# A change to a kernel

A Trainium2 kernel in raw Bass. Each change is traced through the code before it is run; then its result is given, and at the end why.

## The inputs

The reference program's inputs, by name, type and shape:

~~~text
x: float32 [2, 1024, 256]
ctx_1024: float32 [2, 154, 256]
g_xattn: float32 [4]
g_ffn: float32 [4]
L0_xattn_Wq: float32 [256, 256]
L0_xattn_Wk: float32 [256, 256]
L0_xattn_Wv: float32 [256, 256]
L0_xattn_gru_wih: float32 [768, 256]
L0_xattn_gru_whh: float32 [768, 256]
L0_xattn_gru_bih: float32 [768]
L0_xattn_gru_bhh: float32 [768]
L0_xattn_slot_norm_w: float32 [256]
L0_xattn_input_norm_w: float32 [256]
L0_ffn_packed_weight: int32 [16384]
L0_ffn_weight_scale: float32 [1]
L0_ffn_bias: float32 [256]
L1_xattn_wq: float32 [256, 256]
L1_xattn_bq: float32 [256]
L1_xattn_wk: float32 [256, 256]
L1_xattn_bk: float32 [256]
L1_xattn_wv: float32 [256, 256]
L1_xattn_bv: float32 [256]
L1_xattn_wo: float32 [256, 256]
L1_xattn_bo: float32 [256]
L1_ffn_weight: float32 [256, 256]
L1_ffn_aux_weight1: float32 [256, 256]
L1_ffn_aux_weight2: float32 [256, 256]
L1_ffn_bias: float32 [256]
L2_xattn_Wq: float32 [256, 256]
L2_xattn_bq: float32 [256]
L2_xattn_Wk: float32 [256, 256]
L2_xattn_bk: float32 [256]
L2_xattn_Wv: float32 [256, 256]
L2_xattn_bv: float32 [256]
L2_xattn_Wo: float32 [256, 256]
L2_xattn_bo: float32 [256]
L2_ffn_Wr: float32 [8, 256]
L2_ffn_br: float32 [8]
L2_ffn_W1: float32 [8, 1024, 256]
L2_ffn_b1: float32 [8, 1024]
L2_ffn_W2: float32 [8, 256, 1024]
L2_ffn_b2: float32 [8, 256]
L3_xattn_Wq: float32 [256, 256]
L3_xattn_bq: float32 [256]
L3_xattn_Wk: float32 [256, 256]
L3_xattn_bk: float32 [256]
L3_xattn_Wv: float32 [256, 256]
L3_xattn_bv: float32 [256]
L3_ffn_router_w: float32 [32, 256]
L3_ffn_router_bias: float32 [32]
L3_ffn_gate_w: float32 [32, 128, 256]
L3_ffn_up_w: float32 [32, 128, 256]
L3_ffn_down_w: float32 [32, 256, 128]
L3_ffn_sgate_w: float32 [512, 256]
L3_ffn_sup_w: float32 [512, 256]
L3_ffn_sdown_w: float32 [256, 512]
~~~

## The kernel

This version passes the check below. Parts that the changes do not touch are left out, as marked.

~~~python
import itertools
from contextlib import ExitStack
import concourse.bass as bass
from concourse import mybir
F32 = mybir.dt.float32
BF16 = mybir.dt.bfloat16
I32 = mybir.dt.int32
U32 = mybir.dt.uint32
ALU = mybir.AluOpType
ACT = mybir.ActivationFunctionType
AX = mybir.AxisListType
P = 128
B, S, D, M = 2, 1024, 256, 154
C = D // P
T = B * S // P
GT = 4
GN = GT * P
G = T // GT
# ... lines 19 to 22 left out
ITERS = 3
H, HD = 16, 16
# ... lines 25 to 30 stand in the diff
ROUND = 1.5 * 2 ** 23
LN_EPS, RMS_EPS = 1e-5, 1e-6
RSQRT_MAGIC = 0x5F3759DF
NEWTON = 3
class Chain:
    def __init__(self, eng, sem, per_turn=0, turn=0):
        self.eng, self.sem, self.n = eng, sem, 0
        self.base, self.per_turn = turn * per_turn, per_turn
    def step(self, ins):
        ins.then_inc(self.sem, 1)
        self.n += 1
    def settle(self, n=None):
        self.eng.wait_ge(self.sem, self.base + (self.n if n is None else n))
    def close(self):
        assert self.n == self.per_turn, (self.n, self.per_turn)
class Series:
    def __init__(self, sem, totals):
        self.sem, self.base, n = sem, {}, 0
# ... lines 49 to 51 left out
    def at(self, stage, n):
        return self.sem, self.base[stage] + n
class Alternate:
    def __init__(self, even, odd):
        self.series = even, odd
    def of(self, stage):
        return self.series[stage % 2].sem
    def at(self, stage, n):
        return self.series[stage % 2].at(stage, n)
def weight(ap):
    return ap.rearrange("(c p) n -> p c n", p=P)
def build(nc, d, out, last_stage):
    ctx = ExitStack()
    with ctx:
        def sb(name, shape, dt=F32):
            return ctx.enter_context(nc.sbuf_tensor(name, shape, dt))
        def sem(name):
            return ctx.enter_context(nc.semaphore(name))
        def series(name, totals):
            return Series(sem(name), totals)
        psum = ctx.enter_context(nc.psum_tensor("psum", [P, 8, 512], F32))
        bank = [psum[:, i] for i in range(8)]
        x_tok = sb("x_tok", [P, T, D])
        ident = sb("ident", [P, P])
        ones = sb("ones", [P, P])
        ctxT = sb("ctxT", [P, C, BM])
        tanh_g = sb("tanh_g", [P, 8])
        arena = sb("arena", [P, 32768])
        used = [0]
        def carve(cols, *shape, at=None):
            if at is None:
                at = used[0]
# ... lines 84 to 90 stand in the diff
        meanvar = sb("meanvar", [P, 2, GT, 2])
        add_row = sb("add_row", [P, 5, D])
        ident_bf = sb("ident_bf", [P, P], BF16)
        scrap = sb("scrap", [P, 64])
# ... lines 95 to 98 left out
        nwt = sb("nwt", [P, 2, 3, T])
# ... lines 100 to 162 left out
        shift_ln = sb("shift_ln", [P, G, GT])
# ... lines 164 to 192 left out
        probs6T = carve(2 * GN).rearrange("p (u n) -> p u n", u=2)
        probs6R = carve(2 * GN).rearrange("p (u n) -> p u n", u=2)
# ... lines 195 to 204 left out
        tanh_s = xq[:].rearrange("p u n -> p (u n)").bitcast(F32).rearrange("p (u n) -> p u n", u=2)
        xnT_more = arena[:, 28672:28672 + 1024].rearrange("p (c n) -> p c n", c=C)
# ... lines 207 to 214 stand in the diff
        qhidT = arena[:, 30720:31744].rearrange("p (u n) -> p u n", u=2)
        gathered7 = arena[:, 0:T * K4 * D].rearrange("p (t k d) -> p t k d", t=T, k=K4)
        before = sb("before", [P, P], BF16)
        upto = sb("upto", [P, 2, 32], BF16)
# ... lines 219 to 225 stand in the diff
            at = [0]
            def part(cols, dt=F32):
# ... lines 228 to 230 left out
            route[s_] = dict(
                E=E_, K=K_, NT=NT_,
                logits=part(T * E_).rearrange("p (t e) -> p t e", t=T),
                top=part(T * 8).rearrange("p (t k) -> p t k", k=8),
                index=part(T * 8, U32).rearrange("p (t k) -> p t k", k=8),
# ... lines 236 to 240 left out
                picked=part(T * E_).rearrange("p (t e) -> p t e", t=T),
                slot=part(T * K_).rearrange("p (t k) -> p t k", k=K_),
                slot_i=part(T * K_, I32).rearrange("p (t k) -> p t k", k=K_),
                start=part(2 * E_),
                share=part(T * K_).rearrange("p (t k) -> p t k", k=K_) if K_ > 1 else None,
                total=part(2 * T) if K_ > 1 else None,
                count=part(4),
                count_i=part(2, I32),
                tiles_b=part(P // 2, BF16),
                passed=part(NT_ // 2, BF16),
                expert=part(NT_, I32) if s_ == 7 else sb(f"expert{s_}", [1, NT_], I32)[:],
# ... lines 252 to 257 stand in the diff
                            ("query", 1, 1)))
            for k in range(16):
# ... lines 260 to 263 left out
            for n in range(SLOTS):
                yield from slot(n)
            n = SLOTS - 1
            yield from (("back", n, 0), ("back", n, 1), ("project", n, 0), ("project", n, 1))
        def slot(n):
# ... lines 269 to 279 left out
            def settle(*op):
                return [op] if settled is not None else []
# ... lines 282 to 331 left out
        ring, emptied_by = {}, []
# ... lines 333 to 350 left out
        xq_ready = sem("xq_ready")
# ... lines 352 to 369 left out
        zeroed = sem("zeroed")
# ... lines 371 to 374 left out
        ranks_done, count_done, tiles_ready, start_done, slots_ready, passed_ready, expert_done, expert_ready = (
            series(k, {s: 1 for s in (5, 7)}) for k in (
# ... lines 377 to 382 stand in the diff
        hpre_copied, h_act = sem("hpre_copied"), sem("h_act")
        gathered5_in = [sem(f"gathered5_in{g}") for g in range(G)]
        (shares_shifted, shares_exp, shared_hid, shared_done, shared_added, shared_down, shared_tanh, qtanh_ready,
         qgate_ready, qhid_ready, qhidT_ready, w7_loaded) = (
# ... lines 387 to 393 stand in the diff
        scored6, scores_read6, max_ready6, exp_ready6, turned6, main_copied6, rest_copied6, pv_done6 = (
            sem(k) for k in ("scored6", "scores_read6", "max_ready6", "exp_ready6", "turned6", "main_copied6",
# ... lines 396 to 426 left out
        gate_done = {k: sem(f"gate_{k}_done") for k in ("hn", "r", "z", "xn")}
        gate_read = {k: sem(f"gate_{k}_read") for k in ("hn", "r", "z", "xn")}
        cand_ready = sem("cand_ready")
        slotsT_ready = sem("slotsT_ready")
# ... lines 431 to 438 stand in the diff
            pool.memset(ones_bf[:], 1.0).then_inc(route_consts, 1)
            pool.iota(iota_e[:], [[1, 32]], base=0, channel_multiplier=0,
                      allow_small_or_imprecise_dtypes=True).then_inc(route_consts, 1)
            pool.iota(iota_n[:], [[1, 96]], base=0, channel_multiplier=0,
                      allow_small_or_imprecise_dtypes=True).then_inc(route_consts, 1)
            pool.wait_ge(route_consts, 2)
            pool.affine_select(before[:], ones_bf[:], [[1, P]], ALU.is_gt, 0.0, base=0,
                               channel_multiplier=-1).then_inc(route_consts, 1)
            pool.affine_select(upto[:, 0], ones_bf[:, 0:32], [[1, 32]], ALU.is_gt, 0.0, base=0,
                               channel_multiplier=-1).then_inc(route_consts, 1)
            pool.affine_select(upto[:, 1], ones_bf[:, 0:32], [[1, 32]], ALU.is_ge, 0.0, base=0,
                               channel_multiplier=-1).then_inc(route_consts, 1)
# ... lines 451 to 486 left out
        def route_scalar(act, s):
            for g in range(G):
                if g >= 2 and s == 5:
                    act.wait_ge(*logits_done.at(s, g - 1))
                elif g >= 2:
                    act.wait_ge(*x_done.at(6, G))
                copy_turned(act, s, g, place(s, g))
        def route_vector(dve, ch, s, br):
# ... lines 495 to 497 left out
            for g in range(G):
                ts_ = slice(g * GT, (g + 1) * GT)
                dve.wait_ge(*logits_done.at(s, g + 1))
                dve.tensor_tensor(r["logits"][:, ts_], bank[2 + g % 2][:, 0:GT * E].rearrange("p (t e) -> p t e", t=GT),
                                  br.unsqueeze(1).broadcast_to([P, GT, E]), ALU.add).then_inc(logits_read.sem, 1)
# ... lines 503 to 547 left out
                ch.step(dve.tensor_tensor(r["picked"], r["hot"][:, :, k], r["place"], ALU.mult))
                ch.settle()
                ch.step(dve.tensor_reduce(r["slot"][:, :, k], r["picked"], AX.X, ALU.add))
                ch.settle()
            dve.tensor_copy(r["slot_i"], r["slot"]).then_inc(slots_ready.sem, 1)
# ... lines 553 to 562 left out
            dve.tensor_copy(r["expert"][0:1, 0:names.shape[1]], names).then_inc(expert_ready.sem, 1)
        def scatter_gpsimd(pool, s, xs):
# ... lines 565 to 574 stand in the diff
            ch.step(dve.tensor_tensor(share, top, top[:, :, 0:1].broadcast_to([P, T, K4]), ALU.subtract))
            ch.settle()
            dve.tensor_copy(total[:, T:T + 1], gain(7)).then_inc(shares_shifted, 1)
            dve.wait_ge(shares_exp, 1)
            ch.step(dve.tensor_reduce(total[:, 0:T], share, AX.X, ALU.add))
            ch.settle()
            ch.step(dve.reciprocal(total[:, 0:T], total[:, 0:T]))
            ch.settle()
# ... lines 583 to 588 stand in the diff
                if k >= 2:
                    pe.wait_ge(shared_hid, k - 1)
                for j, w in enumerate((sgate, sup)):
# ... lines 592 to 613 left out
        def shared_scalar(act, groups):
            if groups[0] == 0:
                act.wait_ge(shares_shifted, 1)
                act.activation(route[7]["share"], route[7]["share"], ACT.Exp).then_inc(shares_exp, 1)
            for k in range(4 * groups[0], 4 * groups[-1] + 4):
                act.wait_ge(shared_done, k + 1)
                act.activation(tanh_s[:, k % 2], bank[2 * (k % 2)], ACT.Tanh, scale=0.5).then_inc(shared_tanh, 1)
        def shared_vector(dve, ch, groups):
            def add(g):
                for half in range(2):
                    dve.wait_ge(shared_down, 2 * g + half + 1)
                    t0 = g * GT + 2 * half
                    xs = x_tok[:, t0:t0 + 2].rearrange("p t d -> p (t d)")
                    dve.scalar_tensor_tensor(xs, bank[6 + half], gain(7), xs, ALU.mult, ALU.add).then_inc(shared_added, 1)
# ... lines 628 to 638 left out
            add(groups[-1])
        def quads_sync(sp):
# ... lines 641 to 666 stand in the diff
                word = pe.value_load(ex[0:1, bass.ds(q, 1)], min_val=0, max_val=E4 ** 4 - 1)
                return [(word >> (5 * t)) & (E4 - 1) for t in range(4)]
            def turn_in(u, turn):
                pe.wait_ge(*in_loaded[u].at(7, 16 * turn + 16))
                for c in range(C):
                    for t in range(4):
                        ins = pe.transpose(bank[c][:, t * P:(t + 1) * P], qin[:, u, t, c * P:(c + 1) * P], ident[:])
                    ins.then_inc(in_turned.sem, 1)
            def hidden(q, u, experts):
                pe.wait_ge(*inT_ready.at(7, 2 * q + 2))
                for t, e in enumerate(experts):
                    for c in range(C):
                        ins = pe.matmul(bank[2 + t // 2][:, (t % 2) * 2 * F4:(t % 2 + 1) * 2 * F4],
                                        qinT[:, u, c, t * P:(t + 1) * P],
# ... lines 681 to 688 left out
            def output(q, u, experts, first=False):
                if not first:
                    pe.wait_ge(*out_ready.at(7, q))
# ... lines 692 to 696 left out
            def step(q, u, turn, first=False):
                now, ahead = experts_of(q), experts_of(q + 1)
                hidden(q + 1, 1 - u, ahead)
                turn_in(u, turn)
                output(q, u, now, first)
                turn_hidden(q + 1, 1 - u)
# ... lines 703 to 718 left out
        def quads_scalar(act):
            def copy_in(q, u):
                for c in range(C):
                    act.wait_ge(*in_turned.at(7, 2 * q + c + 1))
                    act.activation(qinT[:, u, c], bank[c], ACT.Copy).then_inc(inT_ready.sem, 1)
            def tanh_gate(q, u):
                act.wait_ge(*hidden_done.at(7, q + 1))
                gate = psum[:, 2:4].rearrange("p b (t w n) -> p (b t) w n", t=2, w=2)[:, :, 0]
                act.activation(qtanh[:, u], gate, ACT.Tanh, scale=0.5).then_inc(qtanh_ready, 1)
# ... lines 728 to 734 left out
            with act.Fori(0, NQ // 2 - 1) as j:
# ... lines 736 to 739 left out
            tanh_gate(NQ - 1, 1)
            copy_hidden(NQ - 1, 1)
        def quads_vector(dve):
            up = psum[:, 2:4].rearrange("p b (t w n) -> p (b t) w n", t=2, w=2)[:, :, 1]
            gate = psum[:, 2:4].rearrange("p b (t w n) -> p (b t) w n", t=2, w=2)[:, :, 0]
            def hidden(q, u):
                dve.wait_ge(qtanh_ready, q + 1)
# ... lines 747 to 795 stand in the diff
            def store(i, u):
                sp.dma_start(ys5[bass.ds(i * P, P), :], yout[:, u]).then_inc(stored[u].sem, 16)
            sp.wait_ge(*scattered.at(5, T * 16))
            load(0, 0)
            load(1, 1)
            def step(q, u, first=False):
                sp.wait_ge(*in_turned.at(5, q + 1))
                load(q + 2, u)
                if not first:
                    sp.wait_ge(*out_ready.at(5, q))
                    store(q - 1, 1 - u)
            step(0, 0, first=True)
# ... lines 808 to 811 left out
            for q in range(NT2 - 3, NT2):
                sp.wait_ge(*out_ready.at(5, q + 1))
                store(q, q % 2)
        def expert_tiles_tensor(pe):
            ex = route[5]["expert"]
            def turn_in(u, turn):
                pe.wait_ge(*in_loaded[u].at(5, 16 * turn + 16))
# ... lines 819 to 848 left out
            def step(i, u, turn):
                now, ahead = expert_of(i), expert_of(i + 1)
                hidden(i + 1, 1 - u, ahead)
                turn_in(u, turn)
                output(i, u, now)
                turn_hidden(i + 1, 1 - u)
# ... lines 855 to 890 left out
        def expert_tiles_vector(dve):
            ex = route[5]["expert"]
            def copy_hidden(i, u):
                dve.wait_ge(*hidden_done.at(5, i + 1))
                dve.tensor_copy(hpre[:, u], psum[:, 2:4].rearrange("p b n -> p (b n)")).then_inc(hpre_copied, 1)
            def copy_out(i, u):
                e = dve.value_load(ex[0:1, bass.ds(i, 1)], min_val=0, max_val=E2 - 1)
                dve.wait_ge(*out_done.at(5, i + 1))
                dve.tensor_tensor(yout[:, u], bank[6 + u][:, 0:D], b2row[:, bass.ds(e * D, D)], ALU.add).then_inc(out_ready.sem, 1)
            dve.wait_ge(w5_loaded, 4 * 16)
            dve.wait_ge(*expert_ready.at(5, 1))
            dve.wait_ge(*scattered.at(5, T * 16))
            def steps(j):
                copy_hidden(2 * j + 1, 1)
                dve.wait_ge(*stored[0].at(5, 16 * j))
# ... lines 906 to 974 left out
        def single_context_vector(dve, ch):
            dve.wait_ge(w6_loaded, 4 * 16)
            for k in range(3):
                dve.tensor_reduce(max6[:, k:k + 1], w6[:, k].rearrange("p c n -> p (c n)"), AX.X, ALU.max,
                                  apply_absolute_value=True).then_inc(max_found, 1)
# ... lines 980 to 1065 left out
        def single_vector(dve, ch):
# ... lines 1067 to 1080 left out
            def finish(g):
# ... lines 1082 to 1095 left out
                for t in range(GT):
                    dve.wait_ge(pv_done6, 2 * g + t // 2 + 1)
                    xs = x_tok[:, g * GT + t]
                    ins = dve.scalar_tensor_tensor(xs, bank[6 + t // 2][:, (t % 2) * D:(t % 2 + 1) * D], col6[:, u, 3, t:t + 1],
                                                   xs, ALU.mult, ALU.add)
                    if t == GT - 1:
                        ins.then_inc(x_done.of(6), 1)
# ... lines 1103 to 1135 left out
        def layer_norm_parts(dve, ch, s, g):
# ... lines 1137 to 1142 left out
            for t in range(GT):
                ch.step(dve.bn_aggr(meanvar[:, u, t], stats[:, u, t]))
# ... lines 1145 to 1148 left out
            ch.step(dve.tensor_scalar(v, meanvar[:, u, :, 1], LN_EPS, None, ALU.add))
# ... lines 1150 to 1153 left out
            if s in (3, 4):
                dve.scalar_tensor_tensor(shift_ln[:, g], meanvar[:, u, :, 0], -1.0, y, ALU.mult, ALU.mult)
                dve.tensor_copy(scale_ln[:, g], y).then_inc(ln_ready[s], 1)
# ... lines 1157 to 1163 stand in the diff
                k = ch.n
                yield True
# ... lines 1166 to 1169 left out
        def run(parts, between=()):
# ... lines 1171 to 1189 left out
        def slot_iterations_gpsimd(pool):
            pool.wait_ge(*xnT_ready.at(0, G * C))
            pool.sem_inc(h_ready, 8)
            def squares(turn, q, first=False):
                pool.wait_ge(h_ready, turn * 8 + 2 * q + 2)
                if not first:
                    pool.wait_ge(ms_ready, turn * G + q - 1)
# ... lines 1197 to 1211 left out
        def mha_rows_gpsimd(pool, l):
# ... lines 1213 to 1217 left out
            pool.tensor_tensor(row, row, gain(2 + 2 * l).broadcast_to([P, D]), ALU.mult).then_inc(cvec_ready.sem, 1)
# ... lines 1219 to 1249 left out
        def add_row_gpsimd(pool, s, k, g):
            pool.wait_ge(*xn_ready.at(s, g + 1))
            xs = x_tok[:, g * GT:(g + 1) * GT]
            pool.tensor_tensor(xs, xs, add_row[:, k].unsqueeze(1).broadcast_to([P, GT, D]), ALU.add).then_inc(row_added.sem, 1)
# ... lines 1254 to 1452 left out
        def mha_tensor(pe):
# ... lines 1454 to 1459 left out
            def turn(n, c):
# ... lines 1461 to 1607 left out
        def slot_iterations_scalar(act):
            act.wait_ge(c_rms, 2)
            with act.Fori(0, ITERS) as it:
# ... lines 1611 to 1619 left out
                def gates(q, o):
                    j = 2 * q + o
                    for k, dst, bias, fn in (("hn", gate_u, 5, ACT.Identity), ("r", gate_r, 0, ACT.Tanh),
# ... lines 1623 to 1626 left out
                        act.activation(dst[:, o], bank[dict(hn=4, r=5, z=6)[k]][:], fn, bias=bsum[:, bias, o:o + 1],
                                       scale=0.5).then_inc(gate_read[k], 1)
                def candidate(q, o):
                    j = 2 * q + o
                    act.wait_ge(gate_read["xn"], it * 8 + j + 1)
                    act.activation(cand[:, o], cand[:, o], ACT.Tanh, bias=vec0[:, BIH + 2, o:o + 1]).then_inc(cand_ready, 1)
# ... lines 1633 to 1645 left out
        def ternary_scalar(act):
            for g in range(G):
                if g >= 2:
                    act.wait_ge(*project_ready.at(1, g - 1))
                for c in range(C):
                    act.wait_ge(*turned.at(1, g * C + c + 1))
                    act.activation(qT[:, g % 2, c, 0:GN], bank[c].bitcast(BF16)[:, 0:GN], ACT.Copy).then_inc(xnT_ready.sem, 1)
        def mha_constants_scalar(act):
            act.wait_ge(*x_done.at(0, G))
            act.wait_ge(masks_made, 2)
            act.wait_ge(consts_made, 1)
            act.activation(neg_bf.rearrange("p t (j q) -> p (t j) q", j=4)[:, :, 12:],
                           ones[:, 0:20].unsqueeze(1).broadcast_to([P, 4 * GT, 20]), ACT.Copy, scale=0.0).then_inc(ctx_made, 1)
            rests = ctxR.rearrange("p c b (q m) -> p (c b q) m", q=4)
            act.activation(rests[:, :, MR:], ones[:, 0:32 - MR].unsqueeze(1).broadcast_to([P, 4 * C * B, 32 - MR]), ACT.Copy,
                           scale=0.0)
# ... lines 1662 to 1683 left out
            act.activation(vals.rearrange("p l b r j n -> p (l b r j) n")[:, :, HD:],
                           ones[:, 0:HD].unsqueeze(1).broadcast_to([P, 32 * B, HD]), ACT.Copy).then_inc(ctx_made, 1)
            act.wait_ge(ctx_made, 4)
        def mha_context_scalar(act, l, part):
            k0, k1, v0, v1 = (bank[k] for k in ((2, 3, 4, 5) if l == 0 else (0, 1, 2, 3)))
            if part == 0:
                for o, src in enumerate((k0, k1)):
                    act.wait_ge(*context_done.at(l, o + 1))
                    for b in range(B):
                        for h in range(2):
                            ins = act.activation(keys[:, l, o, b, h, 0:M], src[:, b * M:(b + 1) * M], ACT.Identity,
                                                 bias=kbias[:, l, o, h:h + 1], scale=mask16[:, h:h + 1])
# ... lines 1696 to 1711 left out
        def mha_scalar(act):
# ... lines 1713 to 1715 left out
            def turn(n, c):
                src = filled(("turn", n, c))
                act.activation(xnT[:, 0, c], src, ACT.Copy).then_inc(ring_emptied["scalar"], 1)
            def query(n, o):
                src = filled(("query", n, o))
                act.activation(qhT[:, n % 3, o], src, ACT.Identity,
                               bias=vmha[:, n // G, 0, o:o + 1]).then_inc(ring_emptied["scalar"], 1)
            def shift(n):
                src = filled(("shift", n))
                act.activation(negT[:, n % 2], src.bitcast(BF16)[:, 0:GN], ACT.Copy).then_inc(ring_emptied["scalar"], 1)
            def weigh(n, r):
                act.wait_ge(weigh_done, weighed_at[n, r] + 1)
                act.activation(e_rest if r == 4 else e_head[:, r % 2], psum[:, 0:4], ACT.Exp,
                               scale=HD ** -0.5).then_inc(weighed, 1)
# ... lines 1730 to 1739 left out
                act.wait_ge(*emptied(("tri", g, 1)))
                act.activation(tri_out[:, g % 2], tri_out[:, g % 2], ACT.Tanh).then_inc(tri_tanh, 1)
# ... lines 1742 to 1748 stand in the diff
                if op[0] == "context":
                    mha_context_scalar(act, *op[1:])
                elif op[0] not in ("most", "untangle", "project", "tri", "settle", "rests"):
                    dict(turn=turn, query=query, shift=shift, weigh=weigh, values=values, back=back, tri_turn=tri_turn,
# ... lines 1753 to 1775 left out
        def slot_iterations_vector(dve):
            steps = sem("slot_steps")
            with dve.Fori(0, ITERS) as it:
                ch = Chain(dve, steps, SLOT_STEPS, it)
                def diagonal(q, col, j):
                    if j >= 2:
                        dve.wait_ge(spread_ready, it * 8 + j - 1)
                    dve.tensor_tensor(diag[:, q % 2].rearrange("p (t n) -> p t n", t=GT),
                                      ident[:].unsqueeze(1).broadcast_to([P, GT, P]),
                                      col.unsqueeze(2).broadcast_to([P, GT, P]), ALU.mult).then_inc(diag_ready, 1)
# ... lines 1786 to 1829 left out
                def argument(q, o):
# ... lines 1831 to 1834 left out
                    dve.wait_ge(gate_done["xn"], it * 8 + j + 1)
                    dve.tensor_tensor(cand[:, o], bank[7][:], gate_u[:, o], ALU.add).then_inc(gate_read["xn"], 1)
                def new_slots(q, o):
# ... lines 1838 to 1841 left out
                    dve.wait_ge(gate_done["xn"], it * 8 + 2 * q + 2)
# ... lines 1843 to 1876 left out
                dve.wait_ge(unpacked_ready, k + 1)
                dve.tensor_scalar(tern[:, :, k * 64:(k + 1) * 64], unpacked[:], -1.0, None, ALU.add).then_inc(tern_ready, 1)
# ... lines 1879 to 1885 stand in the diff
            ch.step(dve.tensor_scalar(top, top, 1e-5, None, ALU.max))
            k = ch.n
            yield
            ch.settle(k)
            ch.step(dve.reciprocal(scale, top))
# ... lines 1891 to 1893 left out
            ch.step(dve.tensor_scalar(scale, scale, 127.0, None, ALU.mult))
            ch.step(dve.tensor_scalar(back, top, wscale[:], 1.0 / 127.0, ALU.mult, ALU.mult))
            k = ch.n
            yield
# ... lines 1898 to 1915 stand in the diff
                for k in (2 * g, 2 * g + 1):
                    dve.wait_ge(slotsT_ready, k + 1)
                    xs = x_tok[:, 2 * k:2 * k + 2].rearrange("p t d -> p (t d)")
                    ins = dve.scalar_tensor_tensor(xs, bank[k], gain(0), xs, ALU.mult, ALU.add)
                    if k % 2:
                        ins.then_inc(x_done.of(0), 1)
# ... lines 1922 to 1929 left out
        def next_norm_parts(dve, ch, s, g):
            if s < last_stage:
                dve.wait_ge(*x_done.at(s, g + 1))
                yield from layer_norm_parts(dve, ch, s + 1, g)
        def ternary_vector(dve, ch):
            def finish(g):
                dve.wait_ge(*project_ready.at(1, g + 1))
                dve.wait_ge(*row_added.at(1, g + 1))
                for t in range(GT):
                    xs = x_tok[:, g * GT + t]
                    ins = dve.scalar_tensor_tensor(xs, bank[4 + 2 * (g % 2) + t // 2][:, (t % 2) * D:(t % 2 + 1) * D],
                                                   amax[:, g, 2, t:t + 1], xs, ALU.mult, ALU.add)
                    if t == GT - 1:
                        ins.then_inc(x_done.of(1), 1)
# ... lines 1944 to 1969 left out
        def mha_vector(dve, ch):
# ... lines 1971 to 1974 left out
            def most(n, k):
# ... lines 1976 to 1979 left out
                dve.tensor_reduce(neg[:, n % 2, t, 2 * pair:2 * pair + 2, 2 * c:2 * c + 2],
                                  psum[:, 4:6, 0:2 * M].rearrange("p b (h m) -> p b h m", h=2),
                                  AX.X, ALU.max, negate=True).then_inc(most_found, 1)
# ... lines 1983 to 1989 left out
            def project(n, half):
# ... lines 1991 to 1996 left out
                xs = x_tok[:, t0:t0 + 2].rearrange("p t d -> p (t d)")
                dve.scalar_tensor_tensor(xs, src, gain(s), xs, ALU.mult, ALU.add).then_inc(ring_emptied["vector"], 1)
                if half == 1:
                    dve.wait_ge(*emptied(("project", n, 1)))
                    dve.sem_inc(x_done.of(s), 1)
# ... lines 2002 to 2007 left out
            def settle(g):
                dve.wait_ge(tri_tanh, g + 1)
                xs = x_tok[:, g * GT:(g + 1) * GT].rearrange("p t d -> p (t d)")
                dve.scalar_tensor_tensor(xs, tri_out[:, g % 2], gain(3), xs, ALU.mult, ALU.add).then_inc(x_done.of(3), 1)
                norms[4] = next_norm_parts(dve, ch, 3, g)
# ... lines 2013 to 2033 left out
        def _(sp):
            sp.dma_start(x_tok[:], d["x"].rearrange("(t p) d -> p t d", p=P)).then_inc(x_loaded, 16)
            sp.dma_start(ctxT[:], d["ctxT"].rearrange("(c p) n -> p c n", p=P)).then_inc(ctx_loaded, 16)
            sp.dma_start(tanh_g[:], d["gains"].partition_broadcast(P)).then_inc(gains_loaded, 16)
            for k, name in enumerate(("wq0", "wk0", "wv0")):
# ... lines 2039 to 2044 left out
            for k, name in enumerate(("row1", "row2", "row4", "row6", "row3")):
                sp.dma_start(add_row[:, k], d[name].partition_broadcast(P)).then_inc(rows_loaded, 16)
            for k, name in enumerate(("tri_wT", "tri_a1T", "tri_a2")):
                sp.dma_start(wtri[:, k], weight(d[name])).then_inc(w3_loaded, 16)
# ... lines 2049 to 2057 stand in the diff
                    for k, name in enumerate(("wq", "wk", "wv", "wo")):
                        sp.dma_start(wmha[:, l, k], weight(d[f"{name}{l + 1}"])).then_inc(wmha_loaded[l], 16)
                    sp.dma_start(vmha[:, l], d[f"vec{l + 1}"].rearrange("p (v c) -> p v c", c=C)).then_inc(wmha_loaded[l], 16)
            if last_stage >= 5:
                sp.wait_ge(*x_done.at(3, G))
# ... lines 2063 to 2066 left out
                sp.wait_ge(*x_done.at(4, G))
# ... lines 2068 to 2071 left out
            if last_stage >= 6:
                sp.wait_ge(*out_done.at(5, NT2))
# ... lines 2074 to 2076 left out
            if last_stage >= 7:
                sp.wait_ge(*x_done.at(5, G))
# ... lines 2079 to 2089 left out
            for g in range(G):
                sp.wait_ge(*x_done.at(last_stage, g + 1))
                sp.dma_start(out.rearrange("(t p) d -> p t d", p=P)[:, g * GT:(g + 1) * GT],
                             x_tok[:, g * GT:(g + 1) * GT]).then_inc(out_stored, 16)
            sp.wait_ge(out_stored, G * 16)
        @block.gpsimd
        def _(pool):
            pool.iota(pidx[:, 0:1], [[0, 1]], base=0, channel_multiplier=1).then_inc(masks_made, 1)
            pool.memset(ones[:], 1.0).then_inc(consts_made, 1)
            pool.wait_ge(consts_made, 1)
            pool.affine_select(ident[:], ones[:], [[-1, P]], ALU.is_equal, 0.0, base=0,
                               channel_multiplier=1).then_inc(consts_made, 1)
# ... lines 2102 to 2110 left out
            pool.tensor_tensor(row, row, gain(1).broadcast_to([P, D]), ALU.mult).then_inc(rows_ready, 1)
            row = add_row[:, 3]
            pool.tensor_tensor(row, row, gain(6).broadcast_to([P, D]), ALU.mult).then_inc(rows_ready, 1)
# ... lines 2114 to 2121 left out
                scatter_gpsimd(pool, 5, xs5)
                gather_gpsimd(pool)
# ... lines 2124 to 2131 stand in the diff
            start_slots_tensor(pe)
            context_slots_tensor(pe)
# ... lines 2134 to 2143 left out
            if last_stage >= 5:
                route_tensor(pe, 5, wr5, (w5_loaded, 4 * 16), free=lambda: pe.wait_ge(*x_done.at(4, G)))
# ... lines 2146 to 2149 left out
            if last_stage >= 7:
                route_tensor(pe, 7, wr7, (ws_loaded, 5 * 16), free=lambda: pe.wait_ge(*x_done.at(6, G)))
                shared_tensor(pe, range(G - 1))
                quads_tensor(pe)
                pe.wait_ge(*out_ready.at(7, NQ))
# ... lines 2155 to 2261 left out
~~~

## The check

Each version is built for the chip and then run in the instruction-level simulator with its race detector on. The run must end, and the outputs must be finite and agree with the reference within bounds. A version can fail by a data race, a semaphore race, a deadlock, NaN or inf, wrong values, a read of memory that it has not written, or a refusal by the build. The simulator fills memory that was never written with NaN and refuses most reads of bytes that still belong to an earlier tile.

## Change 1, to the kernel above

~~~diff
--- before.py
+++ after.py
@@ -25,6 +25,8 @@
 E4, K4, F4 = 32, 4, 128
 NT4 = K4 * T + E4
 NQ = NT4 // 4
+EX = 12
+DX = D + EX
 FS = K4 * F4
 E2, F2 = 8, 1024
 NT2 = T + E2
@@ -84,7 +86,7 @@
                 used[0] += cols
             assert at + cols <= 32768
             return arena[:, at:at + cols]
-        xn = sb("xn", [P, G, GT, D])
+        xn = sb("xn", [P, G, GT, DX])
         xq = sb("xq", [P, 2, GT * D], BF16)
         xnT = sb("xnT", [P, 2, C, GN])
         stats = sb("stats", [P, 2, GT, 6])
@@ -207,8 +209,8 @@
         xnT_last = side[:, 3200:3200 + 1024].rearrange("p (c n) -> p c n", c=C)
         hshared = arena[:, 30720:30720 + 2048].rearrange("p (h n) -> p h n", n=GN)
         xn_flat = xn[:].rearrange("p g t d -> p (g t d)")
-        qin = xn_flat[:, 0:2048].rearrange("p (u t d) -> p u t d", u=2, t=4)
-        qinT = xn_flat[:, 2048:4096].rearrange("p (u c n) -> p u c n", u=2, c=C)
+        qin = xn_flat[:, 0:8 * DX].rearrange("p (u t d) -> p u t d", u=2, t=4)
+        qinT = xn_flat[:, 8 * DX:8 * DX + 2048].rearrange("p (u c n) -> p u c n", u=2, c=C)
         qout = xnT[:].rearrange("p u c n -> p (u c n)").rearrange("p (u n) -> p u n", u=2)
         qtanh = arena[:, 28672:29696].rearrange("p (u t n) -> p u t n", u=2, t=4)
         qhid = arena[:, 29696:30720].rearrange("p (u t n) -> p u t n", u=2, t=4)
@@ -219,7 +221,7 @@
         ones_bf = sb("ones_bf", [P, P], BF16)
         iota_e = sb("iota_e", [P, 32])
         iota_n = sb("iota_n", [P, 96])
-        zeros = sb("zeros", [P, D])
+        zeros = sb("zeros", [P, DX])
         route = {}
         for s_, E_, K_, NT_, region in ((5, E2, 1, NT2, xq[:].rearrange("p u n -> p (u n)").bitcast(F32)),
                                       (7, E4, K4, NT4, arena[:, TAIL:28672])):
@@ -252,6 +254,13 @@
                 expert_f=part(NT_) if s_ == 7 else sb(f"expert_f{s_}", [1, NT_])[:])
             assert at[0] <= region.shape[1], at[0]
         SLOTS = 2 * G
+        r7 = route[7]
+        rowid = r7["logits"].rearrange("p t e -> p (t e)")[:, 0:NT4]
+        spare = r7["picked"].rearrange("p t e -> p (t e)")
+        mine = spare[:, 0:32].rearrange("p (u t k) -> p u t k", u=2, t=4)
+        chosen = spare[:, 32:96].rearrange("p (u t w k) -> p u t w k", u=2, t=4, w=2)
+        weight_row = spare[:, 96:112].rearrange("p (u t w) -> p u t w", u=2, t=4)
+        row_i = spare[:, 112:120].bitcast(I32).rearrange("p (u t) -> p u t", u=2)
         def flow():
             yield from (("turn", 0, 0), ("turn", 0, 1), ("query", 0, 0), ("query", 0, 1))
             between = iter((("context", 1, 0), ("turn", 1, 0), ("turn", 1, 1), ("context", 1, 1), ("query", 1, 0),
@@ -377,6 +386,8 @@
                 "ranks_done", "count_done", "tiles_ready", "start_done", "slots_ready", "passed_ready", "expert_done", "expert_ready"))
         scattered = series("scattered", {5: 16 * T, 7: 16 * T * 4})
         in_loaded, stored = ([series(f"{k}{u}", {5: 8 * NT2, 7: 8 * NQ}) for u in range(2)] for k in ("in_loaded", "stored"))
+        selected, chosen_ready, extras_ready, rowid_made = (
+            sem(k) for k in ("selected", "chosen_ready", "extras_ready", "rowid_made"))
         in_turned, inT_ready = (series(k, {5: NT2, 7: 2 * NQ}) for k in ("in_turned", "inT_ready"))
         hidden_done, out_done, out_ready = (series(k, {5: NT2, 7: NQ}) for k in ("hidden_done", "out_done", "out_ready"))
         hidden_turned = series("hidden_turned", {5: 2 * NT2, 7: NQ})
@@ -387,7 +398,8 @@
             sem(k) for k in ("shares_shifted", "shares_exp", "shared_hid", "shared_done", "shared_added", "shared_down",
                              "shared_tanh", "qtanh_ready", "qgate_ready", "qhid_ready", "qhidT_ready", "w7_loaded"))
         ws_loaded = sem("ws_loaded")
-        gathered7_in = [sem(f"gathered7_in{i}") for i in range(G + 1)]
+        gathered7_in = [sem(f"gathered7_in{i}") for i in range(G)]
+        sent7 = [sem(f"sent7_{u}") for u in range(2)]
         w6_loaded, max_found, max_turned, max_diag, max_spread, w6_rounded, kp_done, kp_ready, ctx6_done, ctx6_ready = (
             sem(k) for k in ("w6_loaded", "max_found", "max_turned", "max_diag", "max_spread", "w6_rounded", "kp_done",
                              "kp_ready", "ctx6_done", "ctx6_ready"))
@@ -431,8 +443,8 @@
         x_done = Alternate(series("x_done_even", {s: G for s in (0, 2, 4, 6)}), series("x_done_odd", {s: G for s in (1, 3, 5, 7)}))
         xs5 = nc.dram_tensor("xs5", (NT2 * P, D), F32, kind="Internal").ap()
         ys5 = nc.dram_tensor("ys5", (NT2 * P, D), F32, kind="Internal").ap()
-        xs7 = nc.dram_tensor("xs7", (NT4 * P, D), F32, kind="Internal").ap()
-        ys7 = nc.dram_tensor("ys7", (NT4 * P, D), F32, kind="Internal").ap()
+        xs7 = nc.dram_tensor("xs7", (NT4 * P, DX), F32, kind="Internal").ap()
+        ys7 = nc.dram_tensor("ys7", (1 + T * P * K4, D), F32, kind="Internal").ap()
         block = ctx.enter_context(nc.Block())
         def route_constants_gpsimd(pool):
             pool.memset(zeros[:], 0.0).then_inc(route_consts, 1)
@@ -565,10 +577,12 @@
             r = route[s]
             pool.wait_ge(*slots_ready.at(s, 1))
             pool.wait_ge(zeroed, 2 * 16)
+            if s == 7:
+                pool.wait_ge(extras_ready, 2)
             for n in range(T):
                 for k in range(r["K"]):
                     pool.indirect_dma_start(xs, bass.IndirectOffsetOnAxis(r["slot_i"][:, n, k:k + 1].bitcast(U32), 0),
-                                            xn[:, n // GT, n % GT], None).then_inc(scattered.sem, 16)
+                                            xn[:, n // GT, n % GT, 0:xs.shape[1]], None).then_inc(scattered.sem, 16)
         def shares_vector(dve, ch):
             r = route[7]
             top, share, total = r["top"][:, :, 0:K4], r["share"], r["total"]
@@ -583,6 +597,10 @@
             ch.step(dve.tensor_scalar(total[:, 0:T], total[:, 0:T], gain(7), None, ALU.mult))
             ch.settle()
             ch.step(dve.tensor_tensor(share, share, total[:, 0:T].unsqueeze(2).broadcast_to([P, T, K4]), ALU.mult))
+            ch.settle()
+            extras = xn[:].rearrange("p g t d -> p (g t) d")[:, :, D:]
+            ch.step(dve.tensor_copy(extras[:, :, 0:K4], r["slot"]))
+            dve.tensor_copy(extras[:, :, K4:2 * K4], share).then_inc(extras_ready, 1)
         def shared_tensor(pe, groups):
             def hidden(k):
                 g, h = k // 4, k % 4
@@ -641,26 +659,22 @@
             def load(q, u):
                 sp.dma_start(qin[:, u], xs7[bass.ds(q * 4 * P, 4 * P), :].rearrange("(t p) d -> p t d", p=P)
                              ).then_inc(in_loaded[u].sem, 16)
-            def store(q, u):
-                sp.dma_start(ys7[bass.ds(q * 4 * P, 4 * P), :].rearrange("(t p) d -> p t d", p=P),
-                             qout[:, u].rearrange("p (t d) -> p t d", d=D)).then_inc(stored[u].sem, 16)
             sp.wait_ge(*scattered.at(7, T * K4 * 16))
             load(0, 0)
             load(1, 1)
-            def step(q, u, first=False):
+            def step(q, u):
                 sp.wait_ge(*in_turned.at(7, 2 * (q + 1)))
+                sp.wait_ge(selected, q + 1)
                 load(q + 2, u)
-                if not first:
-                    sp.wait_ge(*out_ready.at(7, q))
-                    store(q - 1, 1 - u)
-            step(0, 0, first=True)
-            step(1, 1)
-            with sp.Fori(1, NQ // 2 - 1) as j:
+            with sp.Fori(0, NQ // 2 - 1) as j:
                 step(2 * j, 0)
                 step(2 * j + 1, 1)
-            for q in range(NQ - 3, NQ):
-                sp.wait_ge(*out_ready.at(7, q + 1))
-                store(q, q % 2)
+            for u in range(2):
+                sp.wait_ge(sent7[u], NQ // 2 * 64)
+            for g in range(G):
+                sp.dma_start(gathered7[:, g * GT:(g + 1) * GT],
+                             ys7[1 + g * GN * K4:1 + (g + 1) * GN * K4].rearrange("(t p k) d -> p t k d", p=P, k=K4)
+                             ).then_inc(gathered7_in[g], 16)
         def quads_tensor(pe):
             ex = route[7]["expert"]
             def experts_of(q):
@@ -747,49 +761,67 @@
                 dve.scalar_tensor_tensor(qtanh[:, u], qtanh[:, u], 1.0, gate, ALU.add, ALU.mult).then_inc(qgate_ready, 1)
                 dve.wait_ge(qgate_ready, q + 1)
                 dve.scalar_tensor_tensor(qhid[:, u], qtanh[:, u], 0.5, up, ALU.mult, ALU.mult).then_inc(qhid_ready, 1)
+            def select(q, u, turn):
+                dve.wait_ge(*in_loaded[u].at(7, 16 * turn + 16))
+                extras = qin[:, u, :, D:]
+                dve.tensor_tensor(mine[:, u], extras[:, :, 0:K4],
+                                  (rowid[:, bass.ds(q * 4, 4)] if not isinstance(q, int) else rowid[:, 4 * q:4 * q + 4]
+                                   ).unsqueeze(2).broadcast_to([P, 4, K4]), ALU.is_equal).then_inc(chosen_ready, 1)
+                dve.wait_ge(chosen_ready, 2 * q + 1)
+                dve.tensor_tensor(chosen[:, u], extras[:, :, K4:].rearrange("p t (w k) -> p t w k", w=2),
+                                  mine[:, u].unsqueeze(2).broadcast_to([P, 4, 2, K4]), ALU.mult).then_inc(chosen_ready, 1)
+                dve.wait_ge(chosen_ready, 2 * q + 2)
+                dve.tensor_reduce(weight_row[:, u], chosen[:, u], AX.X, ALU.add).then_inc(selected, 1)
             def copy_out(q, u):
+                dve.wait_ge(selected, q + 1)
+                dve.tensor_copy(row_i[:, u], weight_row[:, u, :, 1])
                 dve.wait_ge(*out_done.at(7, q + 1))
-                dve.tensor_copy(qout[:, u], psum[:, 6:8].rearrange("p b n -> p (b n)")).then_inc(out_ready.sem, 1)
+                for t in range(4):
+                    ins = dve.tensor_scalar(qout[:, u, t * D:(t + 1) * D], bank[6 + t // 2][:, (t % 2) * D:(t % 2 + 1) * D],
+                                            weight_row[:, u, t, 0:1], None, ALU.mult)
+                ins.then_inc(out_ready.sem, 1)
+            dve.wait_ge(rowid_made, 1)
             hidden(0, 0)
+            select(0, 0, 0)
             hidden(1, 1)
+            select(1, 1, 0)
             copy_out(0, 0)
+            select(2, 0, 1)
             hidden(2, 0)
             copy_out(1, 1)
+            select(3, 1, 1)
             with dve.Fori(1, NQ // 2 - 1) as j:
                 hidden(2 * j + 1, 1)
-                dve.wait_ge(*stored[0].at(7, 16 * j))
+                dve.wait_ge(sent7[0], 64 * j)
                 copy_out(2 * j, 0)
+                select(2 * j + 2, 0, j + 1)
                 hidden(2 * j + 2, 0)
-                dve.wait_ge(*stored[1].at(7, 16 * j))
+                dve.wait_ge(sent7[1], 64 * j)
                 copy_out(2 * j + 1, 1)
+                select(2 * j + 3, 1, j + 1)
             hidden(NQ - 1, 1)
             for u in range(2):
-                dve.wait_ge(*stored[u].at(7, 16 * (NQ // 2 - 1)))
+                dve.wait_ge(sent7[u], 64 * (NQ // 2 - 1))
                 copy_out(NQ - 2 + u, u)
-        combined7 = [range(g * GT, (g + 1) * GT) for g in range(G - 1)]
-        combined7 += [range(T - GT, T - GT // 2), range(T - GT // 2, T)]
-        def gather7_gpsimd(pool):
-            for u in range(2):
-                pool.wait_ge(*stored[u].at(7, NQ // 2 * 16))
-            for i, tiles in enumerate(combined7):
-                for n in tiles:
-                    for k in range(K4):
-                        pool.indirect_dma_start(gathered7[:, n, k], None, ys7, bass.IndirectOffsetOnAxis(
-                            route[7]["slot_i"][:, n, k:k + 1].bitcast(U32), 0)).then_inc(gathered7_in[i], 16)
+        def scatter_out_gpsimd(pool):
+            for q in range(NQ):
+                u = q % 2
+                pool.wait_ge(*out_ready.at(7, q + 1))
+                for t in range(4):
+                    pool.indirect_dma_start(ys7, bass.IndirectOffsetOnAxis(row_i[:, u, t:t + 1].bitcast(U32), 0),
+                                            qout[:, u, t * D:(t + 1) * D], None).then_inc(sent7[u], 16)
         def combine7_vector(dve, ch):
             dve.wait_ge(shared_added, 2 * G)
             ch.settle()
-            for i, tiles in enumerate(combined7):
-                dve.wait_ge(gathered7_in[i], 16 * len(tiles) * K4)
+            for g in range(G):
+                dve.wait_ge(gathered7_in[g], 16)
+                xs = x_tok[:, g * GT:(g + 1) * GT]
                 for k in range(K4):
-                    for n in tiles:
-                        ins = dve.scalar_tensor_tensor(x_tok[:, n], gathered7[:, n, k], route[7]["share"][:, n, k:k + 1],
-                                                       x_tok[:, n], ALU.mult, ALU.add)
-                        if k < K4 - 1:
-                            ch.step(ins)
-                    ch.settle()
-                if tiles[-1] % GT == GT - 1:
-                    ins.then_inc(x_done.of(7), 1)
+                    ins = dve.tensor_tensor(xs, xs, gathered7[:, g * GT:(g + 1) * GT, k], ALU.add)
+                    if k < K4 - 1:
+                        ch.step(ins)
+                        ch.settle()
+                ins.then_inc(x_done.of(7), 1)
         def expert_tiles_sync(sp):
             def load(i, u):
                 sp.dma_start(xin[:, u], xs5[bass.ds(i * P, P), :]).then_inc(in_loaded[u].sem, 16)
@@ -1157,7 +1189,7 @@
                 yield
                 return
             for t in range(GT):
-                ins = dve.tensor_scalar(xn[:, g, t], x_tok[:, g * GT + t], meanvar[:, u, t, 0:1],
+                ins = dve.tensor_scalar(xn[:, g, t, 0:D], x_tok[:, g * GT + t], meanvar[:, u, t, 0:1],
                                         nwt[:, u, 1, t:t + 1], ALU.subtract, ALU.mult)
                 if t == GT - 1:
                     ins.then_inc(xn_ready.of(s), 1)
@@ -1742,7 +1774,7 @@
             def normalise(s, g):
                 act.wait_ge(ln_ready[s], g + 1)
                 for t in range(GT):
-                    ins = act.activation(xn[:, g, t], x_tok[:, g * GT + t], ACT.Identity, bias=shift_ln[:, g, t:t + 1],
+                    ins = act.activation(xn[:, g, t, 0:D], x_tok[:, g * GT + t], ACT.Identity, bias=shift_ln[:, g, t:t + 1],
                                          scale=scale_ln[:, g, t:t + 1])
                 ins.then_inc(xn_ready.of(s), 1)
             for op in flow():
@@ -1879,7 +1911,7 @@
         def quantise(dve, ch, g):
             top, scale, back = (amax[:, g, k] for k in range(3))
             dve.wait_ge(*xn_ready.at(1, g + 1))
-            ch.step(dve.tensor_reduce(top, xn[:, g], AX.X, ALU.max, apply_absolute_value=True))
+            ch.step(dve.tensor_reduce(top, xn[:, g, :, 0:D], AX.X, ALU.max, apply_absolute_value=True))
             k = ch.n
             yield
             ch.settle(k)
@@ -1898,18 +1930,18 @@
             ch.settle(k)
             ch.step(dve.tensor_scalar(back, back, gain(1), None, ALU.mult))
             for t in range(GT):
-                ch.step(dve.tensor_scalar(xn[:, g, t], xn[:, g, t], scale[:, t:t + 1], ROUND, ALU.mult, ALU.add))
+                ch.step(dve.tensor_scalar(xn[:, g, t, 0:D], xn[:, g, t, 0:D], scale[:, t:t + 1], ROUND, ALU.mult, ALU.add))
             k = ch.n
             yield
             ch.settle(k)
-            flat = xn[:, g].rearrange("p t d -> p (t d)")
+            flat = xn[:, g, :, 0:D]
             ch.step(dve.tensor_scalar(flat, flat, -ROUND, 127.0, ALU.add, ALU.min))
             k = ch.n
             yield
             ch.settle(k)
             if g >= 2:
                 dve.wait_ge(*turned.at(1, (g - 1) * C))
-            dve.tensor_scalar(xq[:, g % 2], flat, -128.0, None, ALU.max).then_inc(xq_ready, 1)
+            dve.tensor_scalar(xq[:, g % 2].rearrange("p (t d) -> p t d", d=D), flat, -128.0, None, ALU.max).then_inc(xq_ready, 1)
         def finish_slots_vector(dve, ch):
             dve.wait_ge(gains_ready, 1)
             def finish(g):
@@ -2049,9 +2081,9 @@
             if last_stage >= 5:
                 sp.wait_ge(route_consts, 1)
                 sp.dma_start(xs5.rearrange("(t p) d -> p t d", p=P),
-                             zeros[:].unsqueeze(1).broadcast_to([P, NT2, D])).then_inc(zeroed, 16)
+                             zeros[:, 0:D].unsqueeze(1).broadcast_to([P, NT2, D])).then_inc(zeroed, 16)
                 sp.dma_start(xs7.rearrange("(t p) d -> p t d", p=P),
-                             zeros[:].unsqueeze(1).broadcast_to([P, NT4, D])).then_inc(zeroed, 16)
+                             zeros[:].unsqueeze(1).broadcast_to([P, NT4, DX])).then_inc(zeroed, 16)
             if last_stage >= 2:
                 sp.wait_ge(*x_done.at(0, G))
                 for l in range(2):
@@ -2124,8 +2156,12 @@
             if last_stage >= 6:
                 add_rows_gpsimd(pool, 6, 3)
             if last_stage >= 7:
+                pool.iota(xn[:].rearrange("p g t d -> p (g t) d")[:, :, D + 2 * K4:], [[K4 * P, T], [1, K4]], base=1,
+                          channel_multiplier=K4, allow_small_or_imprecise_dtypes=True).then_inc(extras_ready, 1)
                 scatter_gpsimd(pool, 7, xs7)
-                gather7_gpsimd(pool)
+                pool.iota(rowid, [[P, NT4]], base=0, channel_multiplier=1,
+                          allow_small_or_imprecise_dtypes=True).then_inc(rowid_made, 1)
+                scatter_out_gpsimd(pool)
         @block.tensor
         def _(pe):
             pe.wait_ge(consts_made, 2)
~~~

### Trace

1. Hunks in order.
   - EX=12 and DX=268. `xn` grows to [P,4,4,268] and `zeros` to [P,268].
   - `qin` becomes xn_flat 0:2144 and `qinT` 2144:4192.
   - `rowid` lies over r7 `logits`. `mine`, `chosen`, `weight_row` and `row_i` lie over r7 `picked`.
   - New semaphores: selected, chosen_ready, extras_ready, rowid_made, sent7[2]. gathered7_in shrinks from 5 to 4.
   - xs7 rows are 268 wide, and ys7 has 8193 rows.
   - `scatter_gpsimd` adds a wait, and `shares_vector` writes the extras.
   - `quads_sync` loses its stores and gains the `selected` wait and four plain loads of gathered7.
   - `quads_vector` adds `select` and a scaled `copy_out`.
   - `gather7_gpsimd` becomes `scatter_out_gpsimd`, and `combine7_vector` becomes plain adds.
   - Norm and quantise slices become `0:D`, zeroing is widened, and Pool gains two iotas.

2. Sizes: T=16, G=4, NT4=96, NQ=24. `xn` holds 4288 floats and `qinT` ends at 4192, so it fits. Growth is 768+48 bytes per partition; the total cannot be formed. Net semaphores rise by 5, with the total left out. In `picked` (512 floats), mine takes 32, chosen 64 (2·4·2·4), weight_row 16 and row_i 8, ending at 120. rowid takes 96 of 512. All are disjoint.

3. Are all 12 extra columns written before the scatter? Columns 0:4 come from `r["slot"]`, 4:8 from `share`, and 8:12 from the Pool iota (`D + 2 * K4:`). The share multiply is followed by `ch.settle()` before the copy. `extras_ready` gets one increment from DVE and one from Pool, and the wait is for 2, the full total, so no other mix can satisfy it. The slot copy precedes the signalling copy on the strict FIFO Vector queue and has no later writer before the scatter. Columns D: have no other printed writer between these writes and the scatter.

4. Could `pool.wait_ge(extras_ready, 2)` close a cycle? DVE needs `shares_exp` from ACT, and ACT needs only `shares_shifted` from DVE. Neither printed chain waits for `scattered` at stage 7. The top-level DVE order is left out; on the printed lines there is no cycle.

5. Row matching. The load puts xs7 row (4q+t)·128+p at partition p, tile t. `rowid` is 128·n+p, read at `bass.ds(q * 4, 4)`, so it names the same row. Values below 12288 are exact in fp32. A real row carries its token's four distinct slots, and exactly one matches. A padding row carries zeros: it matches nothing, or at row 0 matches four zeros. Either way weight and id are 0.

6. Output ids: iota gives 1+512·t+4p+k, over 1..8192. ys7 has 8193 rows, so offsets 0..8192 are in bounds. The read `ys7[1 + g * GN * K4 ...]` with "(t p k)" gives 1+2048g+512t+4p+k, the same numbering. Every row from 1 up is written once, because each of the 8192 token/choice pairs owns one slot. The destination slice has shape p t k d, matching the source.

7. Aliases. `rowid` is written by Pool after its `slots_ready` wait. Logits feed the ranking ahead of slots, though those lines are left out. DVE waits for `rowid_made`. `picked` was last used in the slot reduce, which is settled, and later on the same DVE queue `select` writes it. The rest of the routing body between them is not printed.

8. `chosen_ready`: select 0 waits for 1 then 2; select 2 waits for 5 then 6; select 23 waits for 47 then 48. Each is the exact count after two increments per select. `selected` reaches 24. Operand shapes: `mine` is [P,4,4], and `chosen` is [P,4,2,4] with three free dims or fewer after merging, within three-dimensional patterns. The reduction over k gives [P,4,2]. The weight is an fp32 [P,1] pointer scalar against one PSUM tensor, which is legal.

9. May load(q+2) overwrite extras still being read? SP waits for `in_turned` 2(q+1) and `selected` q+1 before loading, which covers both readers. The last trip, j=10, loads 22 and 23. select(22,0,11) waits for 16·11+16=192, twelve loads.

10. Does the added `selected` edge deadlock? select(0) follows DVE hidden(0), which needs the PE's hidden work on tile 0; tile 2 is turned in the PE's step 0. select(1) follows hidden(1), whose matmuls head that same step 0, while tile 3 is turned in step 1. In the middle, select(q) follows copy_out(q-2), whose `output(q-2)` comes two steps before the PE asks for tile q+2. PE prologue lines are left out; the printed step order has no cycle.

11. Reuse of `row_i` and `qout`. copy_out(2) is preceded by `sent7[0]` ≥ 64, the four DMAs of q=0. At j=10 it is 640, and the tail waits for 704, eleven batches. A new batch on u is issued only after that wait, so increments of two batches cannot mix. Both the row_i copy and the four scalings come after it. `weight_row[:, u]` is overwritten by select(q+2) only after copy_out(q) and behind select(q+2)'s own `chosen_ready` waits, whose increments sit on DVE instructions after copy_out(q) and so cover its reads; its RAW is covered by the `selected` wait. The final SP wait, 12·64=768, is the full total.

12. Removed waits. `stored` at stage 7 disappears with its readers; sent7 replaces it. gathered7 loads formerly followed all stores; now they follow all sent7, which imply all out_ready, so arena 0:16384 is no less protected. PE reuse of banks 6,7 still goes by `out_ready`, incremented by the last of four scalings.

13. Row 0 of ys7: 96·128−8192=4096 padding rows write it, within one scatter and across unordered scatters. The Trainium skill's DMA page warns that with a repeated index in one scatter one writer's data lands, and that DMAs on one queue are not ordered. Here the row is never read, since the first read is row 1, so values are safe. Whether the detector reports such write-write overlap turns on how it follows indirect addresses. The stage-7 xs7 scatters are also unordered over one destination tensor, but their rows differ; that does not settle it. This stays a possible data race.

14. combine7: shared_added 2G and `ch.settle()` come first. Each k<3 add is stepped and settled, and the fourth increments x_done. gathered7_in[g] gets exactly 16. The weight already includes gain(7) and the normalisation, so the sum is unchanged apart from rounding.

15. Narrowed views: `flat` is [P,4,256] and `xq` is rearranged to match; normalise, quantise and the stage-5 scatter all use 0:D. Zeroing fills 268 columns of xs7, so padding reads are initialised.

16. Weighing: ordering, counts and numbering close on printed lines. The riskiest new access is the scatter into ys7. Its live rows are unique and closed by the sent7 waits of 768, and the dump row is excluded by the `1 +` read. Residual risks are a detector report on row 0 and left-out uses of `xn`, `zeros` or the route region. A pass is forecast.

Verdict before the run: it passes the check (chance of passing: 71 in 100).

### Result

The version failed with a data race.

~~~text
RaceCondition: Single-core race (core 0)
WRITE(ys7) without proper synchronization with prior op WRITE(ys7) that updates sent7_0 to 64, but this WRITE only waited on sent7_0 >= 0. Both are SDMA packets (numbered per (queue, engine) ring, over the whole run, in the order their producers registered them): prior is packets on SWDGE queue 0 (qPoolDynamic) engines 0,1,2,3,4,5,6,7,8,9,10,11,12,13,14,15 (#99 on engine 0); current is packets on SWDGE queue 0 (qPoolDynamic) engines 0,1,2,3,4,5,6,7,8,9,10,11,12,13,14,15 (#102 on engine 0): the two DMAs spray these bytes over their engines differently (or the simulator does not know which engin [cut]
Prior Instruction I-783 :  PL DMACopy out=[dt.float32@ys7_set:[[256, 8193], [1, 256]]] in=[dt.float32@xnT_set+768:[[2048, 128], [1, 256]], dt.uint32@arena_set+27587:[[32768, 128], [1, 1]], R[Pool_last_index_781]] queue=qPoolDynamic mode=Copy oob_is_err=True cce_op=AluOpType.bypass single_packet=False ant_dge_precooked=False  update:S[sent7_0]+=16
Current Instruction I-793 :  PL DMACopy out=[dt.float32@ys7_set:[[256, 8193], [1, 256]]] in=[dt.float32@xnT_set+1536:[[2048, 128], [1, 256]], dt.uint32@arena_set+27590:[[32768, 128], [1, 1]], R[Pool_last_index_791]] queue=qPoolDynamic mode=Copy oob_is_err=True cce_op=AluOpType.bypass single_packet=False ant_dge_precooked=False  update:S[sent7_1]+=16
~~~

## Trying a fix

Step 13 found it: I-783 (q=0, t=3, sent7_0 to 64) and I-793 (q=1, t=2, sent7_1) both write padding to row 0 of `ys7`; the message is cut after the engines. Each padding row needs its own destination, which also removes duplicates inside one scatter.

~~~diff
--- before.py
+++ after.py
@@ -445,5 +445,5 @@
         ys5 = nc.dram_tensor("ys5", (NT2 * P, D), F32, kind="Internal").ap()
         xs7 = nc.dram_tensor("xs7", (NT4 * P, DX), F32, kind="Internal").ap()
-        ys7 = nc.dram_tensor("ys7", (1 + T * P * K4, D), F32, kind="Internal").ap()
+        ys7 = nc.dram_tensor("ys7", (NT4 * P + T * P * K4, D), F32, kind="Internal").ap()
         block = ctx.enter_context(nc.Block())
         def route_constants_gpsimd(pool):
@@ -674,5 +674,5 @@
             for g in range(G):
                 sp.dma_start(gathered7[:, g * GT:(g + 1) * GT],
-                             ys7[1 + g * GN * K4:1 + (g + 1) * GN * K4].rearrange("(t p k) d -> p t k d", p=P, k=K4)
+                             ys7[NT4 * P + g * GN * K4:NT4 * P + (g + 1) * GN * K4].rearrange("(t p k) d -> p t k d", p=P, k=K4)
                              ).then_inc(gathered7_in[g], 16)
         def quads_tensor(pe):
@@ -775,5 +775,6 @@
             def copy_out(q, u):
                 dve.wait_ge(selected, q + 1)
-                dve.tensor_copy(row_i[:, u], weight_row[:, u, :, 1])
+                rows = rowid[:, bass.ds(q * 4, 4)] if not isinstance(q, int) else rowid[:, 4 * q:4 * q + 4]
+                dve.tensor_tensor(row_i[:, u], weight_row[:, u, :, 1], rows, ALU.max)
                 dve.wait_ge(*out_done.at(7, q + 1))
                 for t in range(4):
@@ -2157,5 +2158,5 @@
                 add_rows_gpsimd(pool, 6, 3)
             if last_stage >= 7:
-                pool.iota(xn[:].rearrange("p g t d -> p (g t) d")[:, :, D + 2 * K4:], [[K4 * P, T], [1, K4]], base=1,
+                pool.iota(xn[:].rearrange("p g t d -> p (g t) d")[:, :, D + 2 * K4:], [[K4 * P, T], [1, K4]], base=NT4 * P,
                           channel_multiplier=K4, allow_small_or_imprecise_dtypes=True).then_inc(extras_ready, 1)
                 scatter_gpsimd(pool, 7, xs7)
~~~

Real ids become 12288 to 20479, above every `rowid`, so the maximum keeps them; a padding row has id 0 and takes its own `rowid`, below 12288. All destinations differ, are in bounds and exact in fp32, and the reads start at 12288. New risks are the int32 output of `tensor_tensor`, one more dynamic slice on the Vector engine, and faults in the later gather or combine that the race hid. A pass is likely. Chance of passing: 80 in 100.

The patched version passed the check.

The patch cures the fault: every scatter destination is now a different row, the scatters stay as unordered as before, and they send as many rows. It gives up DRAM space, with `ys7` at 20480 rows instead of 8193. The message names no row. The patch adds no wait and gives only the padding rows new separate destinations, so its pass bears out that the shared row was row 0. That no two real rows share an id rests on routing lines that are left out, and on this run. The run confirms the int32 output of `tensor_tensor` and the added dynamic slice, and shows no hidden fault behind the race; the patched version was not run on a chip.

## Why change 1 failed

The deciding rule, which the Trainium skill's DMA page gives, is that a completion semaphore orders two DMAs' writes of the same bytes; one queue does not.

Before the change no order was needed: SP's plain stores wrote `ys7` in disjoint blocks of 4·128 rows.

A chip's output would not suffer: the first read is row 1, after both `sent7` waits of 768, so which writer wins row 0 never matters. Only the checker objects.

The trace in hindsight. Steps 6 and 13 hold and decide the case: 4096 padding rows write row 0 "across unordered scatters". Step 13 rightly kept this as "a possible data race" and left open whether the detector follows indirect addresses. Step 16 then let "the dump row is excluded by the `1 +` read" outweigh it and forecast a pass, although the check fails a version for a race between two writes even when no value changes. Step 13's comparison with the xs7 scatters gave the distinguishing fact: those are equally unordered, but every token/choice has its own slot, and that protected them in the passing kernel.

Step 16 calls the live rows "closed by the sent7 waits of 768", which is true, but it does not clear the dump row: those waits order writes before SP's read and order no write against another. The only `sent7` waits are on DVE and SP. Those on DVE hold a batch until the one two earlier on the same u has landed, so adjacent batches stay open.

To carry over. When a change turns per-row results into indirect scatters, check that no two DMAs with no completion wait between them can write the same bytes, a dump row for unused rows included, and that no single scatter names a row twice. A dump row that is never read keeps values safe but still makes a write-write race under this check when two DMAs with no completion wait between them write it.
